# Rebalancing of the first two batches' normalisation, the w1 maxima and the last w1 quantisation piece between ScalarE, GpSimd and VectorE

A Trainium2 kernel in raw Bass, reviewed for correctness before it was run.

## The reference

~~~python
import numpy as np
import jax
import jax.numpy as jnp
def _softmax(x, axis=-1):
    return jax.nn.softmax(x, axis=axis)
def _gelu(x):
    return jax.nn.gelu(x, approximate=True)
def _silu(x):
    return jax.nn.silu(x)
def _sigmoid(x):
    return jax.nn.sigmoid(x)
def _layernorm(x, axis=-1, eps=1e-05):
    m = jnp.mean(x, axis=axis, keepdims=True)
    v = jnp.var(x, axis=axis, keepdims=True)
    return (x - m) / jnp.sqrt(v + eps)
def _scatter_add(tgt, idx, src, axis=0):
    return tgt.at[idx].add(src)
def _segment_sum(src, seg, n):
    return jax.ops.segment_sum(src, seg, n)
kernel_name = 'mk_flamingo_gated_d1_seqx_r2_5f55a1'
def setup_inputs(seed: int=0):
    np.random.seed(seed)
    _w = jnp.asarray
    def _rec_inputs():
        import jax
        import jax.numpy as jnp
        _rk = jax.random.key(seed)
        x = -0.000125 + 0.9999 * jax.random.normal(jax.random.fold_in(_rk, 1), (8, 512, 512), jnp.float32)
        _lenS = 512 - jax.random.randint(jax.random.fold_in(_rk, 7), (8,), 0, max(1, 512 // 4) + 1, jnp.int32)
        _lenS2 = 512 - jax.random.randint(jax.random.fold_in(_rk, 8), (8,), 0, max(1, 512 // 4) + 1, jnp.int32)
        _ctx_1024P = jax.random.normal(jax.random.fold_in(_rk, 11), (8, 16, 512), jnp.float32)
        _ctx_1024c = jax.random.dirichlet(jax.random.fold_in(_rk, 511), 0.3 * jnp.ones((16,), jnp.float32), (8, 512))
        _ctx_1024t = jnp.einsum('bsk,bkd->bsd', _ctx_1024c, _ctx_1024P)
        _ctx_1024t = _ctx_1024t * jax.lax.rsqrt(jnp.mean(jnp.square(_ctx_1024t)) + 1e-12) * 0.953939
        ctx_1024 = -1.52775e-05 + 0.999936 * (_ctx_1024t + 0.3 * jax.random.normal(jax.random.fold_in(_rk, 611), (8, 512, 512), jnp.float32))
        _g = jax.random.normal(jax.random.fold_in(_rk, 9001), (2, 1), jnp.float32)
        _g = jnp.sign(_g) * jnp.maximum(jnp.abs(_g), 1.0) + (_g == 0) * 1.0
        g_xattn = _g[0]
        g_ffn = _g[1]
        return (x, ctx_1024, g_xattn, g_ffn)
    x, ctx_1024, g_xattn, g_ffn = _rec_inputs()
    def _L0_xattn_setup():
        import jax, jax.numpy as jnp
        import numpy as np
        N_HEADS = 4
        IN_FEATURES = 512
        def _channel_attention(qm, km, vm, scale):
            b, n, c = qm.shape
            d = c // N_HEADS
            qh = qm.reshape(b, n, N_HEADS, d).transpose(0, 2, 3, 1)
            kh = km.reshape(b, n, N_HEADS, d).transpose(0, 2, 3, 1)
            vh = vm.reshape(b, n, N_HEADS, d).transpose(0, 2, 3, 1)
            scores = jnp.einsum('bhdn,bhen->bhde', qh, kh) * scale
            attn = jax.nn.softmax(scores, axis=-1)
            out = jnp.einsum('bhde,bhen->bhdn', attn, vh)
            return out.transpose(0, 3, 1, 2).reshape(b, n, c)
        key = jax.random.key(seed)
        ks = jax.random.split(key, 20)
        B, HW, C = (2, 8192, 512)
        inp = {'q': jax.random.normal(ks[0], (B, HW, C), dtype=jnp.float32), 'k': jax.random.normal(ks[1], (B, HW, C), dtype=jnp.float32), 'v': jax.random.normal(ks[2], (B, HW, C), dtype=jnp.float32)}
        names = ['wqg', 'bqg', 'wkg', 'bkg', 'wvg', 'bvg', 'wql', 'bql', 'wkl', 'bkl', 'wvl', 'bvl', 'wp', 'bp']
        for i, n in enumerate(names):
            inp[n] = jax.random.normal(ks[3 + i], (C,), dtype=jnp.float32)
        return inp
    _L0_xattn_all = _L0_xattn_setup()
    _L0_xattn_in = {k: v for k, v in _L0_xattn_all.items() if k in ('wqg', 'bqg', 'wkg', 'bkg', 'wvg', 'bvg', 'wql', 'bql', 'wkl', 'bkl', 'wvl', 'bvl', 'wp', 'bp')}
    del _L0_xattn_all
    def _L0_ffn_setup():
        import jax, jax.numpy as jnp
        import numpy as np
        QP = 127.0
        MIN_RANGE = 1e-06
        def _ste_round(x):
            return x + jax.lax.stop_gradient(jnp.round(x) - x)
        def _quant_per_tensor(x):
            scale = jnp.maximum(jnp.max(jnp.abs(x)), MIN_RANGE) / QP
            return (_ste_round(x / scale), scale)
        def _qlinear(x2d, w, b):
            xq, sx = _quant_per_tensor(x2d)
            wq, sw = _quant_per_tensor(w)
            out = jnp.matmul(xq, wq.T) + b[None, :]
            return out * (sw * sx)
        key = jax.random.key(seed)
        k = jax.random.split(key, 5)
        B, N, D, H = (8, 512, 512, 2048)
        return {'x': jax.random.normal(k[0], (B, N, D), dtype=jnp.float32), 'w1': jax.random.normal(k[1], (H, D), dtype=jnp.float32) * 0.02, 'b1': jax.random.normal(k[2], (H,), dtype=jnp.float32) * 0.02, 'w2': jax.random.normal(k[3], (D, H), dtype=jnp.float32) * 0.02, 'b2': jax.random.normal(k[4], (D,), dtype=jnp.float32) * 0.02}
    _L0_ffn_all = _L0_ffn_setup()
    _L0_ffn_in = {k: v for k, v in _L0_ffn_all.items() if k in ('w1', 'b1', 'w2', 'b2')}
    del _L0_ffn_all
    return {'x': x, 'ctx_1024': ctx_1024, 'g_xattn': g_xattn, 'g_ffn': g_ffn, 'L0_xattn_wqg': _L0_xattn_in['wqg'], 'L0_xattn_bqg': _L0_xattn_in['bqg'], 'L0_xattn_wkg': _L0_xattn_in['wkg'], 'L0_xattn_bkg': _L0_xattn_in['bkg'], 'L0_xattn_wvg': _L0_xattn_in['wvg'], 'L0_xattn_bvg': _L0_xattn_in['bvg'], 'L0_xattn_wql': _L0_xattn_in['wql'], 'L0_xattn_bql': _L0_xattn_in['bql'], 'L0_xattn_wkl': _L0_xattn_in['wkl'], 'L0_xattn_bkl': _L0_xattn_in['bkl'], 'L0_xattn_wvl': _L0_xattn_in['wvl'], 'L0_xattn_bvl': _L0_xattn_in['bvl'], 'L0_xattn_wp': _L0_xattn_in['wp'], 'L0_xattn_bp': _L0_xattn_in['bp'], 'L0_ffn_w1': _L0_ffn_in['w1'], 'L0_ffn_b1': _L0_ffn_in['b1'], 'L0_ffn_w2': _L0_ffn_in['w2'], 'L0_ffn_b2': _L0_ffn_in['b2']}
def reference(x, ctx_1024, g_xattn, g_ffn, L0_xattn_wqg, L0_xattn_bqg, L0_xattn_wkg, L0_xattn_bkg, L0_xattn_wvg, L0_xattn_bvg, L0_xattn_wql, L0_xattn_bql, L0_xattn_wkl, L0_xattn_bkl, L0_xattn_wvl, L0_xattn_bvl, L0_xattn_wp, L0_xattn_bp, L0_ffn_w1, L0_ffn_b1, L0_ffn_w2, L0_ffn_b2):
    import jax
    import jax.numpy as jnp
    def _L0_xattn_ref(q, k, v, wqg, bqg, wkg, bkg, wvg, bvg, wql, bql, wkl, bkl, wvl, bvl, wp, bp):
        import jax, jax.numpy as jnp
        import numpy as np
        N_HEADS = 4
        IN_FEATURES = 512
        def _channel_attention(qm, km, vm, scale):
            b, n, c = qm.shape
            d = c // N_HEADS
            qh = qm.reshape(b, n, N_HEADS, d).transpose(0, 2, 3, 1)
            kh = km.reshape(b, n, N_HEADS, d).transpose(0, 2, 3, 1)
            vh = vm.reshape(b, n, N_HEADS, d).transpose(0, 2, 3, 1)
            scores = jnp.einsum('bhdn,bhen->bhde', qh, kh) * scale
            attn = jax.nn.softmax(scores, axis=-1)
            out = jnp.einsum('bhde,bhen->bhdn', attn, vh)
            return out.transpose(0, 3, 1, 2).reshape(b, n, c)
        scale = IN_FEATURES ** (-0.5)
        att_global = _channel_attention(q * wqg + bqg, k * wkg + bkg, v * wvg + bvg, scale)
        att_local = _channel_attention(q * wql + bql, k * wkl + bkl, v * wvl + bvl, scale)
        att = att_global + att_local
        return 2.0 * att * wp + bp
    def _L0_ffn_ref(x, w1, b1, w2, b2):
        import jax, jax.numpy as jnp
        import numpy as np
        QP = 127.0
        MIN_RANGE = 1e-06
        def _ste_round(x):
            return x + jax.lax.stop_gradient(jnp.round(x) - x)
        def _quant_per_tensor(x):
            scale = jnp.maximum(jnp.max(jnp.abs(x)), MIN_RANGE) / QP
            return (_ste_round(x / scale), scale)
        def _qlinear(x2d, w, b):
            xq, sx = _quant_per_tensor(x2d)
            wq, sw = _quant_per_tensor(w)
            out = jnp.matmul(xq, wq.T) + b[None, :]
            return out * (sw * sx)
        B, N, D = x.shape
        h = _qlinear(x.reshape(-1, D), w1, b1)
        h = jax.nn.gelu(h, approximate=False)
        o = _qlinear(h, w2, b2)
        return o.reshape(B, N, -1)
    x = x + jnp.tanh(g_xattn[0]) * _L0_xattn_ref(_layernorm(x, axis=-1), ctx_1024, ctx_1024, L0_xattn_wqg, L0_xattn_bqg, L0_xattn_wkg, L0_xattn_bkg, L0_xattn_wvg, L0_xattn_bvg, L0_xattn_wql, L0_xattn_bql, L0_xattn_wkl, L0_xattn_bkl, L0_xattn_wvl, L0_xattn_bvl, L0_xattn_wp, L0_xattn_bp)
    x = x + jnp.tanh(g_ffn[0]) * _L0_ffn_ref(_layernorm(x, axis=-1), L0_ffn_w1, L0_ffn_b1, L0_ffn_w2, L0_ffn_b2)
    return x
_drawn_inputs = setup_inputs
def setup_inputs(seed=0):
    import zlib
    import numpy as np
    out = dict(_drawn_inputs(seed))
    spreads = {}
    factors = {}
    for name, (base, spread) in spreads.items():
        noise = np.random.default_rng([zlib.crc32(name.encode()), seed]).standard_normal(out[name].shape)
        drawn = base * np.exp(spread * noise) if base else spread * noise
        out[name] = jnp.asarray(drawn.astype(out[name].dtype))
    for name, factor in factors.items():
        out[name] = (out[name] * factor).astype(out[name].dtype)
    return out
~~~

## The kernel before

This version passed the check below.

Parts that the change does not touch are left out, as marked.

~~~python
from contextlib import ExitStack
import concourse.bass as bass
from concourse import mybir
P = 128
F32 = mybir.dt.float32
BF16 = mybir.dt.bfloat16
ALU = mybir.AluOpType
ACT = mybir.ActivationFunctionType
AX = mybir.AxisListType
EPS = 1e-5
QP = 127.0
MIN_RANGE = 1e-6
MAGIC = 12582912.0
def gated_xattn_ffn(nc, x, ctx, ctxT, gates, cols, turned, b2, rows, blocks, w1T, w2T, out):
    B, N, D = x.shape
    HID = w1T.shape[1]
    NH = D // P
    NT = N // P
    KH = HID // P
    T = B * NT
    SCALE = float(D) ** -0.5
    PIECES = 8
    PW = NH * HID // PIECES
    SLOTS = 3
    CH = 4
    CW = KH // CH * N
    SPILLED = B - SLOTS
    MAXIMA = B * CH - 2 + 2 * KH // CH
    HEAD = P + 1
# ... lines 30 to 35 left out
    spill = nc.dram_tensor("spilled_hidden", (SPILLED * CH, P, CW), F32, kind="Internal").ap()
    with ExitStack() as es:
        def sb(name, shape, dt):
            return es.enter_context(nc.sbuf_tensor(name, shape, dt))
        def sem(name):
            return es.enter_context(nc.semaphore(name))
        X = sb("X", [P, B, NT, D], F32)
# ... lines 43 to 53 left out
        nmean1 = sb("nmean1", [P, NT], F32)
        rstd1 = sb("rstd1", [P, NT], F32)
        nmr1 = sb("nmr1", [P, NT], F32)
        half = sb("half", [P, T], F32)
        acol = sb("acol", [P, 65], F32)
        wp2 = sb("wp2", [P, 2 * NH], F32)
        nb = sb("nb", [P, 2 * NH], F32)
        Z = sb("Z", [P, 2 * NH], F32)
# ... lines 62 to 71 left out
        sc = sb("sc", [P, 24], F32)
        (W1MAX, W1ALL, SW1, ISW1, W2MAX, W2ALL, SW2, ISW2, XMAX, XALL, XROOT, SX, ISX, S1,
         HMAX, HALL, SH, ISH, S2) = (sc[:, i:i + 1] for i in range(19))
        w1max, w2max4 = hmax[:, 0:4 * NH], hmax[:, 4 * NH:4 * NH + CH]
# ... lines 76 to 82 left out
        cT_sb = [cut(NT * D).rearrange("p (h i n) -> p h i n", h=NH, i=NT) for _ in range(2)]
        q_sb = [cut(NT * D).rearrange("p (i h d) -> p i h d", i=NT, h=NH) for _ in range(2)]
        sq_sb = cut(NT * D).rearrange("p (i d) -> p i d", i=NT)
        E_sb = cut(2 * D).rearrange("p (j e) -> p j e", e=P)
# ... lines 87 to 91 left out
        ones = cut(P)
        w_stage = flat[:, 2 * CH * CW:]
        w2f = w2q[:, :].bitcast(F32)
        Tn_sb = w2f[:, 0:1024].rearrange("p (j e) -> p j e", e=P)
# ... lines 96 to 104 left out
        b2t = mid[:, 0:512]
        hq = w1q[:, :].rearrange("p (c k n) -> p c k n", c=CH, n=N)
        WQ, BQ, WV, BV = \
            [[colv[:, (4 * g + c) * NH:(4 * g + c + 1) * NH] for g in range(2)] for c in range(4)]
        WP = colv[:, 8 * NH:9 * NH]
        B1 = colv[:, 9 * NH:9 * NH + KH]
        PS = es.enter_context(nc.psum_tensor("PS", [P, 8, 512], F32))
# ... lines 112 to 117 left out
        OUT_BANK = [0, 1, 6, 7]
        def spread(bank):
            return PS[:, bank, 0:P]
        H_BANK = [0, 1, 2, 3, 6, 7]
# ... lines 122 to 131 left out
        first_in = sem("first_in")
        w1_in = [sem(f"w1_in{k}") for k in range(NH)]
        w2_in = [sem(f"w2_in{n}") for n in range(2)]
        zeroed = sem("zeroed")
        ident_ready = sem("ident_ready")
        ones_ready = sem("ones_ready")
        consts = sem("consts")
        tanh_ready = sem("tanh_ready")
        setup = sem("setup")
        bn_done, aggr_done, ln_step, nmr_done = (sem(n) for n in ("bn_done", "aggr_done", "ln_step", "nmr_done"))
        q_done, ks_step, g_done, sk_done, rh_done = (sem(n) for n in
            ("q_done", "ks_step", "g_done", "sk_done", "rh_done"))
        kc_done, ya_done = sem("kc_done"), sem("ya_done")
        a_done, aT_done, L_done, r_done = (sem(n) for n in ("a_done", "aT_done", "L_done", "r_done"))
        gw_done, s_done, exp_done = (sem(n) for n in ("gw_done", "s_done", "exp_done"))
        rz_done, rw_done, en_done, t_done, tn_done, tl_done = (sem(n) for n in
            ("rz_done", "rw_done", "en_done", "t_done", "tn_done", "tl_done"))
        m_done, c_done, row_done = (sem(n) for n in ("m_done", "c_done", "row_done"))
        o_done, x2_done, nm_done, sq_done, mxd_done = (sem(n) for n in
            ("o_done", "x2_done", "nm_done", "sq_done", "mxd_done"))
        ve_done, last_ve, rstd_done = sem("ve_done"), sem("last_ve"), sem("rstd_done")
        w1_step, w1y_done, w1q_done = (sem(n) for n in ("w1_step", "w1y_done", "w1q_done"))
        w1_all, w2_all, x_all, h_all = (sem(n) for n in ("w1_all", "w2_all", "x_all", "h_all"))
        w2_step, w2y_done, w2q_done = (sem(n) for n in ("w2_step", "w2y_done", "w2q_done"))
        xs_step, xs_pow, scales = (sem(n) for n in ("xs_step", "xs_pow", "scales"))
# ... lines 157 to 176 left out
        def out_parts(p, i):
            return [(0, D // 2), (D // 2, D // 2)] if isinstance(p, int) and (p, i) == (B - 1, NT - 1) else [(0, D)]
        block = es.enter_context(nc.Block())
        @block.sync
        def _(sp):
            def load_x(b):
                sp.dma_start(X[:, b, :, :], x_v[b]).then_inc(x_in[b], 16)
            def load_k(b):
                wait(sp, ks_step, 3 * (b - 1))
                wait(sp, g_done, b - 1)
                sp.dma_start(k_sb[b % 2][:, :, :, 0:P],
                             ctx_v[b].rearrange("p i (h e) -> p i h e", h=NH)).then_inc(k_in[b % 2], 16)
            def load_cT(b):
                wait(sp, o_done, 4 * (b - 1))
                sp.dma_start(cT_sb[b % 2], ctxT[b]).then_inc(cT_in[b % 2], 16)
            def load_w1(k):
                sp.dma_start(w_stage.rearrange("p (k a n) -> p k a n", k=NH, n=PW)[:, k], w1_v[:, k]).then_inc(w1_in[k], 16)
            def load_w2(q):
                sp.wait_ge(w1q_done, q + 1)
                sp.dma_start(w_stage[:, bass.ds(q * PW, PW)].rearrange("p (k n) -> p k n", n=D),
                             w2_v[q]).then_inc(w2_in[2 * q // PIECES], 16)
            sp.dma_start(X[:, 0, 0:2, :], x_v[0][:, 0:2, :]).then_inc(first_in, 16)
            sp.dma_start(X[:, 0, 2:4, :], x_v[0][:, 2:4, :]).then_inc(x_in[0], 16)
            load_k(0)
            load_x(1)
            load_w1(0)
            load_k(1)
            load_x(2)
            load_cT(0)
            load_w1(1)
            load_k(2)
            load_x(3)
            load_cT(1)
            for b in range(2, B):
                if b + 1 < B:
                    load_k(b + 1)
                if b + 2 < B:
                    load_x(b + 2)
                load_cT(b)
                if b in (2, 3):
                    load_w1(b)
            for q in range(PIECES):
                load_w2(q)
            for g in range(SPILLED):
                for c in range(CH):
                    sp.wait_ge(gelu_done, KH * g + (c + 1) * KH // CH + len(H_BANK))
                    sp.dma_start(spill[g * CH + c], ring[:, (g % SLOTS) * CH + c, :]).then_inc(spilled[g % SLOTS], 16)
            for p in range(B):
                if p + SLOTS < B:
                    g, s = (p + SLOTS + SPILLED) % B, (p + SPILLED) % SLOTS
                    for c in range(CH):
                        sp.wait_ge(hq_done, KH * p + (c + 1) * KH // CH)
                        if p == 0 and c == 0:
                            for n in range(SLOTS):
                                sp.wait_ge(spilled[n], 16 * CH * len(range(n, SPILLED, SLOTS)) + 1)
                        sp.dma_start(ring[:, s * CH + c, :], spill[g * CH + c]).then_inc(back_in[s][c], 16)
                if p >= 1:
                    g = (p - 1 + SPILLED) % B
                    sp.wait_ge(out_done, NT * (p + 2))
                    sp.dma_start(out_v[g], X[:, g, :, :]).then_inc(stored, 16)
            g = (B - 1 + SPILLED) % B
            parts = [(i, a, n) for i in range(NT) for a, n in out_parts(B - 1, i)]
            for m, (i, a, n) in enumerate(parts):
                sp.wait_ge(out_done, NT * (B + 1) + m + 1)
                sp.dma_start(out_v[g, :, i, a:a + n], X[:, g, i, a:a + n]).then_inc(stored, 16)
            sp.wait_ge(stored, 16 * (B - 1 + len(parts)))
        @block.gpsimd
        def _(pool):
# ... lines 245 to 261 left out
            def rstd_x(b):
                pool.wait_ge(aggr_done, 4 * b + 4)
                wait(pool, q_done, 4 * b)
                nc.gpsimd.tensor_scalar(ve1[:, :], mv[:, :, 1], EPS, 1.0, ALU.add, ALU.mult).then_inc(ln_step, 1)
                nc.gpsimd.tensor_scalar(nmean1[:, :], mv[:, :, 0], -1.0, 1.0, ALU.mult, ALU.mult).then_inc(ln_step, 1)
                pool.wait_ge(ln_step, 3 * b + 2)
                nc.gpsimd.tensor_tensor(rstd1[:, :], ve1[:, :], half[:, 0:NT], ALU.pow).then_inc(ln_step, 1)
                pool.wait_ge(ln_step, 3 * b + 3)
                nc.gpsimd.tensor_tensor(nmr1[:, :], nmean1[:, :], rstd1[:, :], ALU.mult).then_inc(nmr_done, 1)
            def key_sum(b):
                pool.wait_ge(k_in[b % 2], loads(b))
                wait(pool, sk_done, b)
                k = k_sb[b % 2]
                nc.gpsimd.tensor_tensor(ksum, k[:, 0, :, 0:P], k[:, 1, :, 0:P], ALU.add).then_inc(ks_step, 1)
                for i in range(2, NT):
                    pool.wait_ge(ks_step, 3 * b + i - 1)
                    nc.gpsimd.tensor_tensor(ksum, ksum, k[:, i, :, 0:P], ALU.add).then_inc(ks_step, 1)
            def key_rows(b):
                pool.wait_ge(kc_done, b - 1)
                nc.gpsimd.tensor_tensor(Rh[0:64, :], Rh[0:64, :], rowc[0:64, :], ALU.mult).then_inc(rh_done, 1)
            def weighted(b):
# ... lines 283 to 288 left out
            def rstd_out(b):
                if b < B - 1:
                    pool.wait_ge(sq_done, 4 * b + 4)
                    nc.gpsimd.tensor_scalar(ve2[:, 4 * b:4 * b + 4], ssq[:, 4 * b:4 * b + 4], 1.0 / D, EPS,
                                            ALU.mult, ALU.add).then_inc(ve_done, 1)
                if b < B - 1:
                    pool.wait_ge(ve_done, b + 1)
                else:
                    pool.wait_ge(last_ve, 1)
                nc.gpsimd.tensor_tensor(rstd[:, 4 * b:4 * b + 4], ve2[:, 4 * b:4 * b + 4], half[:, 0:4],
                                        ALU.pow).then_inc(rstd_done, 1)
            def quantise_w1(q):
                pool.wait_ge(w1_step, 4 * NH + 4)
                w = w_stage[:, q * PW:q * PW + PW]
                nc.gpsimd.tensor_scalar(w, w, ISW1, MAGIC, ALU.mult, ALU.add).then_inc(w1y_done, 1)
                pool.wait_ge(w1y_done, q + 1)
                nc.gpsimd.tensor_scalar(w1q[:, q * PW:q * PW + PW], w, -MAGIC, 1.0, ALU.add, ALU.mult).then_inc(w1q_done, 1)
            pool.wait_ge(consts, 9)
            for b in range(-2, B + 1):
# ... lines 308 to 310 left out
                    key_rows(b + 1)
                if b + 2 < B:
                    key_sum(b + 2)
                if 1 <= b < B:
                    rstd_out(b - 1)
                if b == B - 2:
                    quantise_w1(0)
                    quantise_w1(1)
                    pool.wait_ge(en_done, 8 * B)
                    for q in range(2, 5):
                        quantise_w1(q)
                if b == B - 1:
                    for q in range(5, PIECES):
                        quantise_w1(q)
                if b == B:
                    rstd_out(b - 1)
                if 0 <= b < B - 2:
                    weighted(b + 1)
            pool.wait_ge(xs_step, 4)
            nc.gpsimd.tensor_tensor(XROOT, XALL, half[:, 0:1], ALU.pow).then_inc(xs_pow, 1)
            pool.wait_ge(w2_step, 8)
            pool.wait_ge(mxd_done, B)
            for n, q in enumerate(range(CH)):
                w = w_stage[:, q * CW:(q + 1) * CW]
                nc.gpsimd.tensor_scalar(w, w, ISW2, MAGIC, ALU.mult, ALU.add).then_inc(w2y_done, 1)
                pool.wait_ge(w2y_done, n + 1)
                nc.gpsimd.tensor_scalar(w2q[:, q * CW:(q + 1) * CW], w, -MAGIC, 1.0,
                                        ALU.add, ALU.mult).then_inc(w2q_done, 1)
        @block.scalar
        def _(act):
# ... lines 341 to 347 left out
            def squares(b, tiles):
                out = q_sb[0].rearrange("p i h d -> p i (h d)") if b == B - 1 else sq_sb
                if b < B - 1:
                    wait(act, mxd_done, b)
# ... lines 352 to 370 left out
            def key_copy(b):
                act.wait_ge(sk_done, b + 1)
                act.wait_ge(r_done, b)
                nc.scalar.activation(Rh[0:64, :], psK, ACT.Identity, scale=1.0, bias=acol[0:64, 64:65]).then_inc(kc_done, 1)
            def left_rows(b):
                act.wait_ge(aT_done, b + 1)
                wait(act, r_done, b)
                nc.scalar.activation(L_sb[0:64, :], psA, ACT.Copy).then_inc(L_done, 1)
            def local_out(b):
                wait(act, o_done, 4 * (b - 1))
                for h in range(NH):
                    nc.scalar.activation(M_sb[b % 2][:, h, :], psT[:, NH + h, :], ACT.Copy,
                                         scale=WV[1][:, h:h + 1]).then_inc(tl_done, 1)
            def normalise(b):
                act.wait_ge(nmr_done, b + 1)
                wait(act, g_done, b - 1)
                for i in range(NT):
                    nc.scalar.activation(q_sb[b % 2][:, i].rearrange("p h d -> p (h d)"), X[:, b, i, :], ACT.Identity,
                                         scale=rstd1[:, i:i + 1], bias=nmr1[:, i:i + 1]).then_inc(q_done, 1)
            def exponentials(b):
                wait(act, t_done, b)
                wait(act, rz_done, b)
                for j in range(2 * NH):
                    act.wait_ge(s_done, 8 * b + j + 1)
                    nc.scalar.activation(E_sb[:, j, :], S_sb[:, j, :], ACT.Exp, scale=-1.0, bias=nb[:, j:j + 1],
                                         accum_out=Z[:, j:j + 1]).then_inc(exp_done, 1)
            normalise(0)
            act.wait_ge(cols_in, 16)
            act.wait_ge(spread_done, 1)
# ... lines 400 to 403 left out
            left_rows(0)
            normalise(1)
            exponentials(0)
            for g in range(2):
# ... lines 408 to 411 left out
            for b in range(B):
# ... lines 413 to 418 left out
                if b + 2 < B:
                    normalise(b + 2)
                if b + 1 < B:
                    exponentials(b + 1)
                if b == B - 2:
                    squares(b, range(NT - 1))
                elif b == B - 1:
                    squares(b - 1, range(NT - 1, NT))
                    squares(b, range(NT))
                else:
                    squares(b, range(NT))
            nc.scalar.preload_act_table(ACT.Gelu)
            act.wait_ge(t_done, B)
            act.wait_ge(xs_step, 7)
            for i in (1, 3):
                nc.scalar.activation(ring[:, 3, i * D:(i + 1) * D], X[:, 0, i, :], ACT.Identity,
                                     scale=rstd[:, i:i + 1], bias=nmr1[:, i:i + 1]).then_inc(ya_done, 1)
            act.wait_ge(scales, 1)
            def group(g, s, turn, last):
# ... lines 438 to 453 left out
            for k in range(2 * KH // CH):
                r = ring[:, (SPILLED % SLOTS) * CH + k // (KH // CH), k % (KH // CH) * N:(k % (KH // CH) + 1) * N]
                nc.scalar.activation(r, r, ACT.Copy, scale=ISH, bias=MAGIC).then_inc(hy_done, 1)
            def chunk(s, turn, c):
                act.wait_ge(back_in[s][c], 16 * turn + 1)
                r = ring[:, s * CH + c, :]
                nc.scalar.activation(r, r, ACT.Copy, scale=ISH, bias=MAGIC).then_inc(hy_done, KH // CH)
            def position(p, g, s, turn, par):
                for c in range(2 if p == 0 else 1, CH):
                    chunk(s, turn, c)
                if not (isinstance(p, int) and p == B - 1):
                    n = (s + 1) % SLOTS
                    chunk(n, turn + (1 if n == SPILLED % SLOTS else 0), 0)
            positions(act, position)
        @block.vector
        def _(dve):
            V = nc.vector
            dve.sem_inc(out_done, 2 * NT)
            def statistics(b):
                for i in range(NT):
                    if i == 0:
                        dve.wait_ge(first_in if b == 0 else x_in[b], 16)
                        wait(dve, aggr_done, 4 * b)
                    if b == 0 and i == 2:
                        dve.wait_ge(x_in[0], 16)
                    V.bn_stats(st[:, i, :], X[:, b, i, :]).then_inc(bn_done, 1)
                wait(dve, nmr_done, b)
                for i in range(NT):
                    dve.wait_ge(bn_done, 4 * b + i + 1)
                    V.bn_aggr(mv[:, i, :], st[:, i, :]).then_inc(aggr_done, 1)
            def columns(b):
# ... lines 485 to 499 left out
            def key_rows(b):
                dve.wait_ge(sk_done, b + 1)
                wait(dve, r_done, b)
                V.scalar_tensor_tensor(Rh[0:64, :], psK, acol[0:64, 64:65], rowc[0:64, :], ALU.add,
                                       ALU.mult).then_inc(rh_done, 1)
            def scores(b):
                dve.wait_ge(r_done, b + 1)
                dve.wait_ge(gw_done, 2 * b + 2)
                for j in range(2 * NH):
                    V.tensor_tensor_reduce(S_sb[:, j, :], S_sb[:, j, :], psR[:, j, :], -SCALE, 3.0e38, ALU.add, ALU.min,
                                           nb[:, j:j + 1]).then_inc(s_done, 1)
            def largest_square(b):
                dve.wait_ge(sq_done, 4 * b + 4)
                V.tensor_reduce(mxd[:, 4 * b:4 * b + 4], sq_sb, AX.X, ALU.max).then_inc(mxd_done, 1)
            def largest_of_tiles(b, tiles):
                out = q_sb[0].rearrange("p i h d -> p i (h d)") if b == B - 1 else sq_sb
                for i in tiles:
                    dve.wait_ge(sq_done, 4 * b + i + 1)
                    mm = V.tensor_reduce(mxd[:, 4 * b + i:4 * b + i + 1], out[:, i], AX.X, ALU.max)
                if NT - 1 in tiles:
                    mm.then_inc(mxd_done, 1)
            def w1_max(pieces):
                for n in pieces:
                    dve.wait_ge(w1_in[n // 4], 16)
                    V.tensor_reduce(w1max[:, n:n + 1], w_stage[:, n * HID // 4:(n + 1) * HID // 4], AX.X, ALU.max,
                                    apply_absolute_value=True).then_inc(w1_step, 1)
            def w1_scale():
                dve.wait_ge(w1_all, 1)
                V.tensor_reduce(W1ALL, spread(6), AX.X, ALU.max).then_inc(w1_step, 1)
                dve.wait_ge(w1_step, 4 * NH + 2)
                V.tensor_scalar(SW1, W1ALL, MIN_RANGE, 1.0 / QP, ALU.max, ALU.mult).then_inc(w1_step, 1)
                dve.wait_ge(w1_step, 4 * NH + 3)
                V.reciprocal(ISW1, SW1).then_inc(w1_step, 1)
            def w2_max(k):
                dve.wait_ge(w2_in[k // 2], 16 * PIECES // 2)
                V.tensor_reduce(w2max4[:, k:k + 1], w_stage[:, k * CW:(k + 1) * CW], AX.X, ALU.max,
                                apply_absolute_value=True).then_inc(w2_step, 1)
            def reciprocals(b):
                dve.wait_ge(exp_done, 8 * b + 8)
                wait(dve, rw_done, b)
                V.reciprocal(rZ[:, :], Z[:, :]).then_inc(rz_done, 1)
            def weighted(b):
                dve.wait_ge(rz_done, b + 1)
                V.tensor_tensor(rw[:, :], rZ[:, :], wp2[:, :], ALU.mult).then_inc(rw_done, 1)
                dve.wait_ge(rw_done, b + 1)
                for j in range(2 * NH):
                    V.tensor_scalar(E_sb[:, j, :], E_sb[:, j, :], rw[:, j:j + 1], None, ALU.mult).then_inc(en_done, 1)
            def constant_row(b):
                dve.wait_ge(scaled, 2 * NH + 3)
                dve.wait_ge(c_done, b + 1)
                wait(dve, o_done, 4 * b)
                V.tensor_tensor(c_sb, psC, bpt, ALU.add).then_inc(row_done, 1)
            def value_weights(b):
                dve.wait_ge(tn_done, 2 * b + 1)
                for h in range(NH):
                    dve.wait_ge(tl_done, NH * b + h + 1)
                    V.scalar_tensor_tensor(M_sb[b % 2][:, h, :], psT[:, h, :], WV[0][:, h:h + 1], M_sb[b % 2][:, h, :],
                                           ALU.mult, ALU.add).then_inc(m_done, 1)
            def add_product(b, tiles):
                for i in tiles:
                    dve.wait_ge(o_done, 4 * b + i + 1)
                    V.scalar_tensor_tensor(X[:, b, i, :], PS[:, OUT_BANK[i], :], 1.0, X[:, b, i, :], ALU.mult, ALU.add,
                                           accum_out=sums[:, 4 * b + i:4 * b + i + 1]).then_inc(x2_done, 1)
            def weight_constants():
                dve.wait_ge(cols_in, 16)
                dve.wait_ge(tanh_ready, 1)
                for g in range(2):
                    V.tensor_scalar(wp2[:, NH * g:NH * g + NH], WP, 2.0, tg[:, 0:1], ALU.mult, ALU.mult)
                dve.wait_ge(ident_ready, 1)
                V.tensor_copy(identb[:, :], ident[:, :]).then_inc(setup, 1)
                dve.wait_ge(setup, 1)
            statistics(0)
            weight_constants()
            statistics(1)
            w1_max(range(0, 3))
            dve.wait_ge(blocks_in, 32)
            for b in range(-1, B):
                if 1 <= b and b + 2 < B:
                    statistics(b + 2)
                if b == B - 2:
                    w1_max(range(13, 16))
                if b + 1 < B:
                    columns(b + 1)
                    products(b + 1)
                if 1 <= b < B - 2:
                    w1_max([b + 7])
                if b == B - 2:
                    dve.wait_ge(w1_step, 4 * NH)
                    V.tensor_reduce(W1MAX, w1max, AX.X, ALU.max).then_inc(w1_step, 1)
                if 1 <= b < B - 1:
                    largest_square(b - 1)
                if b == -1:
                    key_rows(0)
                    w1_max([3])
                if b == 0:
                    key_rows(1)
                    w1_max(range(4, 6))
                if b == B - 2:
                    w1_scale()
                if b == B - 1:
                    largest_of_tiles(b - 1, range(NT - 1))
                    value_weights(b)
                    constant_row(b)
                    largest_of_tiles(b - 1, range(NT - 1, NT))
                elif b >= 0:
                    constant_row(b)
                    value_weights(b)
                if b + 1 < B:
                    scores(b + 1)
                if b == -1:
                    statistics(2)
                    reciprocals(0)
                    weighted(0)
                if b == 0:
                    w1_max(range(6, 8))
                if b >= 0:
                    add_product(b, range(NT - 1))
                    if b + 1 < B:
                        reciprocals(b + 1)
                    if b + 2 == B:
                        weighted(b + 1)
                    add_product(b, range(NT - 1, NT))
            largest_of_tiles(B - 1, range(NT))
            V.tensor_scalar(ve2[:, T - 4:T], ssq[:, T - 4:T], 1.0 / D, EPS, ALU.mult, ALU.add).then_inc(last_ve, 1)
            dve.wait_ge(ve_done, B - 1)
            dve.wait_ge(last_ve, 1)
            V.reciprocal(sums[:, :], ve2[:, :]).then_inc(xs_step, 1)
            dve.wait_ge(mxd_done, B)
            dve.wait_ge(xs_step, 1)
            V.tensor_tensor(mxd[:, :], mxd[:, :], sums[:, :], ALU.mult).then_inc(xs_step, 1)
            dve.wait_ge(xs_step, 2)
            V.tensor_reduce(XMAX, mxd[:, :], AX.X, ALU.max).then_inc(xs_step, 1)
            dve.wait_ge(x_all, 1)
            V.tensor_reduce(XALL, spread(3), AX.X, ALU.max).then_inc(xs_step, 1)
            dve.wait_ge(xs_pow, 1)
# ... lines 635 to 638 left out
            dve.wait_ge(xs_step, 6)
            V.tensor_tensor(nmr1[:, :], nmean[:, 0:NT], rstd[:, 0:NT], ALU.mult).then_inc(xs_step, 1)
            def x_scale():
                V.reciprocal(SX, ISX).then_inc(xs_step, 1)
# ... lines 643 to 646 left out
            def quantise_x(g, s, turn):
                if isinstance(g, int) and g == 2:
                    s = 1
                    dve.wait_ge(xT_done, 2)
                    dve.wait_ge(xq_done, 8)
                else:
                    dve.wait_ge(spilled[s], 16 * CH * turn + 1)
                if isinstance(g, int) and g >= SLOTS:
# ... lines 655 to 659 left out
                def normal(i, inc):
                    V.tensor_scalar(yt[:, i, :], X[:, g, i, :],
                                    nmean[:, bass.ds(4 * g + i, 1)], rstd[:, bass.ds(4 * g + i, 1)],
                                    ALU.add, ALU.mult).then_inc(y_done, inc)
                def to_integers(i):
                    if i % 2 == 0:
                        dve.wait_ge(y_done, i + 2)
                    else:
                        dve.wait_ge(ya_done, (i + 1) // 2)
                    V.tensor_scalar(xq[:, i * D:(i + 1) * D], yt[:, i, :], MAGIC, MAGIC, ALU.add,
                                    ALU.subtract).then_inc(xq_done, 1)
                if first:
                    normal(0, 2)
                    normal(2, 2)
                    for i in range(NT):
                        to_integers(i)
                else:
                    for i in range(NT):
                        normal(i, 1)
                    dve.wait_ge(y_done, 4 * g + 4)
                    V.tensor_scalar(xq, yt.rearrange("p i d -> p (i d)"), MAGIC, MAGIC, ALU.add,
                                    ALU.subtract).then_inc(xq_done, 4)
            def evacuate(g, s):
# ... lines 683 to 735 left out
            def finish(p, g, par):
                dve.wait_ge(xb_done, 2 * p + 2)
                for i in range(NT):
                    dve.wait_ge(product_done, NT * p + i + 2)
                    for a, n in out_parts(p, i):
                        xi = X[:, g, i, a:a + n]
                        V.scalar_tensor_tensor(xi, PS[:, par * NT + i, a:a + n], S2, xi,
                                               ALU.mult, ALU.add).then_inc(out_done, 1)
            def chunk(p, s, c):
                dve.wait_ge(hy_done, KH * p + (c + 1) * KH // CH)
# ... lines 746 to 751 left out
            for k in range(2 * KH // CH):
                c, n = k // (KH // CH), k % (KH // CH)
                dve.wait_ge(hy_done, k + 1)
                V.tensor_scalar(hq[:, c, n], ring[:, (SPILLED % SLOTS) * CH + c, n * N:(n + 1) * N], MAGIC, None,
                                ALU.subtract).then_inc(hq_done, 1)
            for c in range(2, CH - 1):
# ... lines 758 to 761 left out
            def add_bias(g, half):
                xg = X[:, g, 2 * half:2 * half + 2, :]
                V.tensor_tensor(xg, xg, b2t.rearrange("p (i d) -> p i d", i=1).to_broadcast([P, 2, D]),
                                ALU.add).then_inc(xb_done, 1)
            def position(p, g, s, turn, par):
                chunk(p, s, CH - 1)
                if not (isinstance(p, int) and p == B - 1):
                    for c in range(CH - 1):
                        if c < 2:
                            add_bias(g, c)
                        chunk(p + 1, (s + 1) % SLOTS, c)
                else:
                    add_bias(g, 0)
                    add_bias(g, 1)
# ... lines 776 to 779 left out
        def _(pe):
            def keep_warm(n, bank=2):
                for _ in range(n):
                    nc.tensor.matmul(PS[:, bank, 0:P], ident[:, :], ident[:, :], start=True, stop=True)
            def across(bank, column):
                return nc.tensor.transpose(spread(bank), column.to_broadcast([P, P]), ident[:, :])
            def gram(b):
                pe.wait_ge(k_in[b % 2], loads(b))
                pe.wait_ge(q_done, 4 * b + 4)
                for h in range(NH):
                    if h % 2 == 0:
                        wait(pe, x2_done, 4 * (b - 2) + h // 2 + 1)
                    for i in range(NT):
                        mm = nc.tensor.matmul(psG[:, h // 2, h % 2, :], q_sb[b % 2][:, i, h, :], k_sb[b % 2][:, i, h, :],
                                              start=(i == 0), stop=(i == NT - 1))
                mm.then_inc(g_done, 1)
# ... lines 796 to 836 left out
                for i in range(NT):
                    for h in range(NH):
                        mm = nc.tensor.matmul(PS[:, OUT_BANK[i], h * P:(h + 1) * P], cT_sb[b % 2][:, h, i, :],
                                              M_sb[b % 2][:, h, :], start=False, stop=(h == NH - 1))
                    mm.then_inc(o_done, 1)
            pe.wait_ge(ident_ready, 1)
            keep_warm(8, 6)
            pe.wait_ge(ones_ready, 1)
            pe.wait_ge(rows_in, 16)
            for n, bank in enumerate((2, 3, 7)):
                mm = nc.tensor.matmul(PS[:, bank, :], ones[0:1, :], row_vectors[:, n * D:(n + 1) * D], start=True, stop=True)
            mm.then_inc(spread_done, 1)
            keep_warm(2, 6)
            pe.wait_ge(nmr_done, 1)
            keep_warm(3, 6)
            for i in range(NT - 1):
                pe.wait_ge(q_done, i + 1)
                keep_warm(2, 6)
            pe.wait_ge(consts, 9)
            for b in range(-1, B):
                if b + 1 < B:
                    gram(b + 1)
                if b == B - 1:
                    pe.wait_ge(scaled, 2 * NH)
                    pe.wait_ge(m_done, 4 * b)
                    pe.wait_ge(tn_done, 2 * b)
                    keep_warm(4, 2)
                if b >= 0:
                    turn_weights(b)
                if b == B - 1:
                    pe.wait_ge(s_done, 8 * B)
                    keep_warm(4, 4)
                if b + 1 < B:
                    key_sums(b + 1)
# ... lines 871 to 873 left out
                if b == B - 2:
                    pe.wait_ge(w1_step, 4 * NH + 1)
                    across(6, W1MAX).then_inc(w1_all, 1)
                if b + 1 < B:
                    rank_terms(b + 1)
                if b == -1:
                    pe.wait_ge(s_done, 2)
                    keep_warm(2, 6)
                if b == B - 2:
                    pe.wait_ge(w1_step, 4 * NH + 2)
                if b >= 0:
                    value_product(b)
# ... lines 886 to 895 left out
            pe.sem_inc(gelu_done, len(H_BANK))
            w1v = w1q[:, :].rearrange("p (k n) -> p k n", k=NH)
            for i in range(NT):
                pe.wait_ge(sq_done, NT * (B - 1) + i + 1)
                keep_warm(3)
            pe.wait_ge(rstd_done, B - 1)
            keep_warm(4)
            pe.wait_ge(mxd_done, B)
            keep_warm(4)
            pe.wait_ge(xs_step, 3)
            across(3, XMAX).then_inc(x_all, 1)
            keep_warm(3)
            pe.wait_ge(xs_step, 4)
            keep_warm(4)
            pe.wait_ge(xs_step, 6)
            keep_warm(3)
            transposes(0, 0)
            pe.wait_ge(w1q_done, PIECES)
            def group(g, s, turn, last):
                for h in range(KH):
                    if g == 1 and h == 1:
                        pe.wait_ge(xqT_done, 5)
                        pe.wait_ge(w2_step, 5)
                        across(4, W2MAX).then_inc(w2_all, 1)
                    if h == (KH // 2 if g == 0 else KH // 4 if g == 1 else 3 * KH // 4) and not last:
                        if g == 1:
                            pe.wait_ge(w2_step, 6)
                        transposes(g + 1, (s + 1) % SLOTS)
                    pe.wait_ge(gelu_done, KH * g + h + 1)
                    for k in range(NH):
# ... lines 926 to 933 left out
            for k in range(KH // CH):
                pe.wait_ge(gelu_done, KH * B - KH // CH + k + 1 + len(H_BANK))
                keep_warm(1, 4)
            pe.wait_ge(hm_done, MAXIMA)
            keep_warm(1, 4)
            pe.wait_ge(hs_step, 1)
            across(5, HMAX).then_inc(h_all, 1)
            keep_warm(4, 4)
            pe.wait_ge(hscale, 1)
            keep_warm(3, 4)
            def position(p, g, s, turn, par):
                pe.wait_ge(out_done, NT * (p + 1))
# ... lines 946 to 960 left out
_OUT = ((8, 512, 512), "float32")
def kernel(**inputs):
# ... lines 963 to 967 left out
    B, N, D = v["x"].shape
    NH = D // P
# ... lines 970 to 1004 left out
    args = [nc.dram_tensor(n, a.shape, mb.dt.from_np(a.dtype), kind="ExternalInput").ap() for n, a in arrays.items()]
    args.append(nc.dram_tensor("out_0", _OUT[0], mb.dt.from_np(np.dtype(_OUT[1])), kind="ExternalOutput").ap())
# ... lines 1007 to 1010 left out
~~~

## The change

The change shortens the start and the tail of the attention phase by moving work between engines. For batches 0 and 1, VectorE normalises tiles 2 and 3 while ScalarE normalises tiles 0 and 1, so the first gram products can start sooner. The absolute-maximum passes over w1 move later on VectorE, and two w1 loads are issued earlier. VectorE also quantises the last of the eight w1 pieces, reporting it on its own semaphore `w1v_done`, so GpSimd has one piece less before the feed-forward phase.

~~~diff
--- before.py
+++ after.py
@@ -140,9 +140,9 @@
         setup = sem("setup")
         bn_done, aggr_done, ln_step, nmr_done = (sem(n) for n in ("bn_done", "aggr_done", "ln_step", "nmr_done"))
         q_done, ks_step, g_done, sk_done, rh_done = (sem(n) for n in
             ("q_done", "ks_step", "g_done", "sk_done", "rh_done"))
-        kc_done, ya_done = sem("kc_done"), sem("ya_done")
+        kc_done, ya_done, w1v_done = sem("kc_done"), sem("ya_done"), sem("w1v_done")
         a_done, aT_done, L_done, r_done = (sem(n) for n in ("a_done", "aT_done", "L_done", "r_done"))
         gw_done, s_done, exp_done = (sem(n) for n in ("gw_done", "s_done", "exp_done"))
         rz_done, rw_done, en_done, t_done, tn_done, tl_done = (sem(n) for n in
             ("rz_done", "rw_done", "en_done", "t_done", "tn_done", "tl_done"))
@@ -191,9 +191,12 @@
                 sp.dma_start(cT_sb[b % 2], ctxT[b]).then_inc(cT_in[b % 2], 16)
             def load_w1(k):
                 sp.dma_start(w_stage.rearrange("p (k a n) -> p k a n", k=NH, n=PW)[:, k], w1_v[:, k]).then_inc(w1_in[k], 16)
             def load_w2(q):
-                sp.wait_ge(w1q_done, q + 1)
+                if q < PIECES - 1:
+                    sp.wait_ge(w1q_done, q + 1)
+                else:
+                    sp.wait_ge(w1v_done, 1)
                 sp.dma_start(w_stage[:, bass.ds(q * PW, PW)].rearrange("p (k n) -> p k n", n=D),
                              w2_v[q]).then_inc(w2_in[2 * q // PIECES], 16)
             sp.dma_start(X[:, 0, 0:2, :], x_v[0][:, 0:2, :]).then_inc(first_in, 16)
             sp.dma_start(X[:, 0, 2:4, :], x_v[0][:, 2:4, :]).then_inc(x_in[0], 16)
@@ -206,16 +209,17 @@
             load_w1(1)
             load_k(2)
             load_x(3)
             load_cT(1)
+            load_w1(2)
             for b in range(2, B):
                 if b + 1 < B:
                     load_k(b + 1)
                 if b + 2 < B:
                     load_x(b + 2)
                 load_cT(b)
-                if b in (2, 3):
-                    load_w1(b)
+                if b == 2:
+                    load_w1(3)
             for q in range(PIECES):
                 load_w2(q)
             for g in range(SPILLED):
                 for c in range(CH):
@@ -319,9 +323,9 @@
                     pool.wait_ge(en_done, 8 * B)
                     for q in range(2, 5):
                         quantise_w1(q)
                 if b == B - 1:
-                    for q in range(5, PIECES):
+                    for q in range(5, PIECES - 1):
                         quantise_w1(q)
                 if b == B:
                     rstd_out(b - 1)
                 if 0 <= b < B - 2:
@@ -383,9 +387,9 @@
                                          scale=WV[1][:, h:h + 1]).then_inc(tl_done, 1)
             def normalise(b):
                 act.wait_ge(nmr_done, b + 1)
                 wait(act, g_done, b - 1)
-                for i in range(NT):
+                for i in range(NT if b > 1 else 2):
                     nc.scalar.activation(q_sb[b % 2][:, i].rearrange("p h d -> p (h d)"), X[:, b, i, :], ACT.Identity,
                                          scale=rstd1[:, i:i + 1], bias=nmr1[:, i:i + 1]).then_inc(q_done, 1)
             def exponentials(b):
                 wait(act, t_done, b)
@@ -468,8 +472,13 @@
         @block.vector
         def _(dve):
             V = nc.vector
             dve.sem_inc(out_done, 2 * NT)
+            def normalise(b):
+                dve.wait_ge(nmr_done, b + 1)
+                for i in (2, 3):
+                    V.tensor_scalar(q_sb[b % 2][:, i].rearrange("p h d -> p (h d)"), X[:, b, i, :], rstd1[:, i:i + 1],
+                                    nmr1[:, i:i + 1], ALU.mult, ALU.add).then_inc(q_done, 1)
             def statistics(b):
                 for i in range(NT):
                     if i == 0:
                         dve.wait_ge(first_in if b == 0 else x_in[b], 16)
@@ -533,8 +542,13 @@
             def w2_max(k):
                 dve.wait_ge(w2_in[k // 2], 16 * PIECES // 2)
                 V.tensor_reduce(w2max4[:, k:k + 1], w_stage[:, k * CW:(k + 1) * CW], AX.X, ALU.max,
                                 apply_absolute_value=True).then_inc(w2_step, 1)
+            def quantise_last_w1():
+                w = w_stage[:, (PIECES - 1) * PW:PIECES * PW]
+                V.tensor_scalar(w, w, ISW1, MAGIC, ALU.mult, ALU.add).then_inc(w1_step, 1)
+                dve.wait_ge(w1_step, 4 * NH + 5)
+                V.tensor_scalar(w1q[:, (PIECES - 1) * PW:PIECES * PW], w, -MAGIC, 1.0, ALU.add, ALU.mult).then_inc(w1v_done, 1)
             def reciprocals(b):
                 dve.wait_ge(exp_done, 8 * b + 8)
                 wait(dve, rw_done, b)
                 V.reciprocal(rZ[:, :], Z[:, :]).then_inc(rz_done, 1)
@@ -569,57 +583,61 @@
                 V.tensor_copy(identb[:, :], ident[:, :]).then_inc(setup, 1)
                 dve.wait_ge(setup, 1)
             statistics(0)
             weight_constants()
+            normalise(0)
             statistics(1)
-            w1_max(range(0, 3))
             dve.wait_ge(blocks_in, 32)
             for b in range(-1, B):
                 if 1 <= b and b + 2 < B:
                     statistics(b + 2)
                 if b == B - 2:
-                    w1_max(range(13, 16))
+                    w1_max(range(10, 16))
                 if b + 1 < B:
                     columns(b + 1)
                     products(b + 1)
                 if 1 <= b < B - 2:
-                    w1_max([b + 7])
+                    w1_max([b + 4])
                 if b == B - 2:
                     dve.wait_ge(w1_step, 4 * NH)
                     V.tensor_reduce(W1MAX, w1max, AX.X, ALU.max).then_inc(w1_step, 1)
                 if 1 <= b < B - 1:
                     largest_square(b - 1)
                 if b == -1:
                     key_rows(0)
-                    w1_max([3])
+                    normalise(1)
                 if b == 0:
                     key_rows(1)
-                    w1_max(range(4, 6))
                 if b == B - 2:
                     w1_scale()
                 if b == B - 1:
                     largest_of_tiles(b - 1, range(NT - 1))
                     value_weights(b)
                     constant_row(b)
                     largest_of_tiles(b - 1, range(NT - 1, NT))
+                    quantise_last_w1()
                 elif b >= 0:
+                    if b == 0:
+                        statistics(2)
                     constant_row(b)
                     value_weights(b)
                 if b + 1 < B:
                     scores(b + 1)
                 if b == -1:
-                    statistics(2)
+                    w1_max(range(0, 2))
                     reciprocals(0)
                     weighted(0)
                 if b == 0:
-                    w1_max(range(6, 8))
+                    w1_max(range(2, 4))
                 if b >= 0:
                     add_product(b, range(NT - 1))
                     if b + 1 < B:
                         reciprocals(b + 1)
                     if b + 2 == B:
                         weighted(b + 1)
                     add_product(b, range(NT - 1, NT))
+                    if b == 0:
+                        w1_max([4])
             largest_of_tiles(B - 1, range(NT))
             V.tensor_scalar(ve2[:, T - 4:T], ssq[:, T - 4:T], 1.0 / D, EPS, ALU.mult, ALU.add).then_inc(last_ve, 1)
             dve.wait_ge(ve_done, B - 1)
             dve.wait_ge(last_ve, 1)
@@ -845,14 +863,10 @@
             pe.wait_ge(rows_in, 16)
             for n, bank in enumerate((2, 3, 7)):
                 mm = nc.tensor.matmul(PS[:, bank, :], ones[0:1, :], row_vectors[:, n * D:(n + 1) * D], start=True, stop=True)
             mm.then_inc(spread_done, 1)
-            keep_warm(2, 6)
             pe.wait_ge(nmr_done, 1)
-            keep_warm(3, 6)
-            for i in range(NT - 1):
-                pe.wait_ge(q_done, i + 1)
-                keep_warm(2, 6)
+            keep_warm(4, 6)
             pe.wait_ge(consts, 9)
             for b in range(-1, B):
                 if b + 1 < B:
                     gram(b + 1)
@@ -909,9 +923,10 @@
             keep_warm(4)
             pe.wait_ge(xs_step, 6)
             keep_warm(3)
             transposes(0, 0)
-            pe.wait_ge(w1q_done, PIECES)
+            pe.wait_ge(w1q_done, PIECES - 1)
+            pe.wait_ge(w1v_done, 1)
             def group(g, s, turn, last):
                 for h in range(KH):
                     if g == 1 and h == 1:
                         pe.wait_ge(xqT_done, 5)
~~~

## The check

The check is the build for the chip, then a run in the instruction-level simulator with its race detector on. The run must end, and the outputs must be finite and agree with the reference within bounds. The ways it can end:

A. it passes
B. a data race: two accesses to the same memory (SBUF, PSUM or DRAM) that nothing orders, a PSUM bank conflict among them
C. a semaphore race: a wait that different increments can meet, or an increment or clear that is not ordered with a wait and can change what the wait sees
D. deadlock or hang: instructions wait on each other for ever, whether the build finds the cycle, the simulator stops, or the run times out
E. NaN or inf turns up in an output or on the way
F. wrong values: finite, but they differ from the reference by more than the check allows
G. a read of memory that was never written or still holds another tile's data, or an access out of bounds
H. the build refuses the kernel: no space, an operand or instruction that the hardware rules do not allow, or a check of the builder such as low-precision accumulation
I. the chip stops the program with an error

## The review, before the run

**`q_done`, now raised by two engines.** This place deserves the least trust.
- ScalarE adds 2 and VectorE adds 2 for each of batches 0 and 1. ScalarE adds 4 per batch from batch 2 on.
- The visible waits are `pe.wait_ge(q_done, 4 * b + 4)` in `gram` and `wait(pool, q_done, 4 * b)` in `rstd_x`. The single-step PE waits on 1, 2 and 3, which either engine could have met, are removed.
- Batch 1 increments on either engine could only reach the count early if they ran before all four of batch 0. Both `normalise(1)` bodies wait `nmr_done >= 2`. That comes from `rstd_x(1)`, which itself waits `q_done >= 4`.
- The same chain through `rstd_x(2)` and `q_done >= 8` guards batch 2. Each threshold therefore needs one fixed set of increments. A detector that rejects any unordered pair of increments would still object.

**`rstd1`, `nmr1`, `q_sb`.**
- GpSimd overwrites the statistics for b+1 only after `q_done >= 4(b+1)`, which covers the VectorE readers.
- `q_sb[0]` is rewritten by `normalise(2)` after `g_done >= 1`. PE's `gram(0)` had waited for all four tiles.
- X tiles 2 and 3 were already awaited on VectorE by `statistics`.
- The arithmetic is x·rstd + (−mean·rstd), as on ScalarE.

**Deadlock at the start.**
- VectorE `normalise(0)` needs `rstd_x(0)`, which needs only `statistics(0)` and constants. `statistics(1)` follows and feeds `rstd_x(1)`.
- `normalise(1)` sits after `key_rows(0)`. The GpSimd work it needs depends on earlier VectorE work, on ScalarE's `normalise(0)` and on loads, none of which needs `normalise(1)`.
- `statistics(2)` now comes after `key_rows(1)`, which needs `sk_done >= 2` and hence `key_sum(1)`. GpSimd issues that before it would block in `rstd_x(2)`, given the loop's visible b+2 pattern. No cycle appears.
- `weight_constants` waits `tanh_ready` before `normalise(0)`. ScalarE must raise it without needing `gram(0)`. The line is left out, but the tanh uses only the gates.

**w1 maxima.**
- Pieces run 0–1, 2–3, 4, then b+4 for b=1..5 (5–9), then 10–15: all sixteen, once each.
- `w1_step` is 16, then 17 (W1MAX), 18, 19, 20 (ISW1), 21 (last piece). The new wait `4 * NH + 5` is 21. The PE waits of 17 and 18 and GpSimd's 20 still hold.

**Earlier `load_w1(2)`.**
- It writes its own quarter of `w_stage`, outside the first two ring slots.
- By then SP has passed `g_done >= 1` in `load_k(2)`, so PE's early row-vector matmuls are complete even if something early shared those bytes. `load_w1(3)` still follows `o_done >= 4`.

**Last w1 piece.**
- GpSimd handles q=0..6, so `w1q_done` ends at 7. SP waits at most 7 on it, then `w1v_done >= 1` for q=7. PE waits 7 and 1. No visible wait still asks for 8.
- The in-place rounding is followed by a wait before the second pass, and `w1v_done` is on that second pass. The DMA into piece 7 therefore follows both reads.
- ISW1 is written on VectorE a full iteration earlier with no direct wait. `weighted(B-1)` waits `rz_done` from a later VectorE instruction, which covers it.
- If bytes of `w1q` piece 7 hold attention temporaries, GpSimd formerly relied on `en_done` 64 and `sq_done` 28. VectorE has just waited `sq_done >= 28` in `largest_of_tiles(b - 1, range(NT - 1, NT))`, and `weighted(B-1)` is its own earlier work. GpSimd's earlier reads reach VectorE through `rh_done`, PE and `r_done >= 8`.
- Pieces 5 and 6 on GpSimd and piece 7 on VectorE are disjoint columns.

**Operands and numerics.** One `[P,1]` pointer with an immediate, or two fp32 pointers, are legal for `tensor_scalar`. The magic-number rounding is the same fp32 operation on either engine, and integers up to 127 are exact in a bf16 `w1q`.

**PSUM.** Only warm-up matmuls in bank 6 were removed or shortened. `gram(0)` keeps its full wait.

Chances: A 81, B 6, C 5, D 4, E 0, F 1, G 1, H 1, I 1.

Forecast: A.

## The result

The version passed the check. It also gave the right result on a Trainium2 chip.

## An earlier try

An earlier version of this change failed with a semaphore race:

~~~text
SemaphoreRace: PE (I-2300) waits for semaphore $136 q_done >= 1, which can be met by DVE (I-1333) (incremented it to 1) and also by Activation (I-549) (incremented it to 3), Activation (I-550) (incremented it to 4): on hardware the wait may pass after either.
~~~

From that version to this one:

~~~diff
--- before.py
+++ after.py
@@ -859,21 +859,19 @@
                     mm.then_inc(o_done, 1)
             pe.wait_ge(ident_ready, 1)
             keep_warm(8, 6)
             pe.wait_ge(ones_ready, 1)
             pe.wait_ge(rows_in, 16)
             for n, bank in enumerate((2, 3, 7)):
                 mm = nc.tensor.matmul(PS[:, bank, :], ones[0:1, :], row_vectors[:, n * D:(n + 1) * D], start=True, stop=True)
             mm.then_inc(spread_done, 1)
             pe.wait_ge(nmr_done, 1)
-            keep_warm(2, 6)
-            pe.wait_ge(q_done, 1)
-            keep_warm(2, 6)
+            keep_warm(4, 6)
             pe.wait_ge(consts, 9)
             for b in range(-1, B):
                 if b + 1 < B:
                     gram(b + 1)
                 if b == B - 1:
                     pe.wait_ge(scaled, 2 * NH)
                     pe.wait_ge(m_done, 4 * b)
                     pe.wait_ge(tn_done, 2 * b)
                     keep_warm(4, 2)
~~~

## Which parts matter

Each of these was run through the same check:

- the change without its part at lines 622 to 913 (from `largest_of_tiles(B - 1, range(NT))`) of the kernel before: failed with a semaphore race ("SemaphoreRace: PE (I-2301) waits for semaphore $136 q_done >= 1, which can be met by DVE (I-1333) (incremented it to 1) and also by Activation (I-549) (incremented it to 3), Activation (I-550) (incremented it to 4): on hardware the wait may pass after either.")

## Why

The evidence decides one place outright: `q_done`. The rest stands on the passing check, the right result on the chip and a reading of the code.

**`q_done`, raised by two engines.** For each of batches 0 and 1, ScalarE raises it twice (`for i in range(NT if b > 1 else 2)`) and VectorE twice (`for i in (2, 3)`). Nothing orders the two pairs against each other.
- A wait for all four of a batch is still well defined, because every order of the four ends at the same total. `pe.wait_ge(q_done, 4 * b + 4)` in `gram` and `wait(pool, q_done, 4 * b)` in `rstd_x` are of this kind, and the passing run shows that the check accepts them.
- A wait for fewer is not well defined. The earlier try kept `pe.wait_ge(q_done, 1)` between warm-up matmuls. The detector reported that DVE could meet it, and that Activation could too.
- The run without the part at lines 622 to 913 puts back the old loop with `pe.wait_ge(q_done, i + 1)` and gets the same kind of report, again at `q_done >= 1`.
- That wait guarded no data. It only paced `keep_warm`, which reads `ident`; `gram` has its own wait. Dropping it and writing `keep_warm(4, 6)` was the only difference between the earlier try and this version.

**Batches kept apart.** Both `normalise(1)` bodies wait `nmr_done >= 2`. That increment comes from `rstd_x(1)`, which first waits `q_done >= 4`. So no batch 1 increment can stand in for a missing one of batch 0. Without that wait in `rstd_x`, `rstd1` could be overwritten while ScalarE still reads it for batch 0 (not run).

**The last w1 piece.** GpSimd now does q = 0 to 6, so `w1q_done` ends at 7.
- SP waits at most 7 on it and then `sp.wait_ge(w1v_done, 1)`. PE waits `PIECES - 1` and then `w1v_done`. A wait left at 8 would never be met (not run by itself; the part removed above spans the PE wait too, but the race was reported first).
- `w1v_done` sits on the second pass, after the last read of the staged piece, so `load_w2(7)` cannot overwrite it early. On the first pass it would let the DMA land under the second read (not run).
- Between the passes, `dve.wait_ge(w1_step, 4 * NH + 5)` is 21: 16 maxima, then W1MAX, W1ALL, SW1, ISW1, then this pass. The Trainium skill's page "VectorE: DVE Perf Modes" says that program order alone does not make a read-after-write on that engine safe.
- ISW1 is covered by `dve.wait_ge(rz_done, b + 1)` in `weighted(B - 1)`, which waits on a later VectorE instruction.

**Maxima.** Pieces 0–1, 2–3, 4, 5–9 and 10–15 make sixteen, once each. One missing would leave `dve.wait_ge(w1_step, 4 * NH)` waiting for ever (not run by itself; the part removed above takes `w1_max([4])` with it, but the race was reported first).

**Moved work at the start.** `statistics(2)` now stands behind `key_rows(1)`, `load_w1(2)` is issued earlier, and so is `load_w1(3)`, which moves from b = 3 to b = 2. The passing run shows neither a cycle nor a race.

Not settled: whether the new places of `load_w1(2)`, `load_w1(3)` and `statistics(2)` have any slack, what the memory layout in the left-out lines contributes, and whether the version is faster.

## On a chip

The version also gave the right result on a Trainium2 chip, so nothing is left open about the values of that run. Timing is open: by the SBUF skill page, VectorE's two added `tensor_scalar` passes over the last w1 piece may take the port pair shared with GpSimd and block it while they run. No timing is shown.

## The review in hindsight

The forecast was right. The step that decided it was the account of `q_done`: the review put it first as the place of least trust, gave the increments of each engine per batch, and noted that the single-step PE waits on 1, 2 and 3, "which either engine could have met", are removed. The earlier try and the run with that part put back both failed exactly there.

The review then closed the remaining thresholds through the chain `nmr_done`, `rstd_x`, `q_done >= 4`, which is the right argument. It left one doubt standing: "A detector that rejects any unordered pair of increments would still object." The passing run settles it. In these runs unordered increments were accepted where the wait needs all of them, and refused at `q_done >= 1`, which needs only some.

The counts for `w1_step`, `w1q_done` and `w1v_done` agree with the code.

## What to carry to other kernels

When work that raised one semaphore in order is split over two engines, go through every wait on that semaphore again. A wait for the whole batch can keep its meaning, but check that no increment of a later batch can come before it is met. A wait for a partial count that either engine's increments can meet, because nothing orders the two, is refused by the check as a semaphore race, even if it only paces warm-up work. If such a wait guards no data, it can be removed. If it guards data and the increments stay unordered, it has to be replaced, for example by a wait for the full count or by a semaphore of the second engine's own, as `w1v_done` is here, with every count on the old semaphore checked again.
